# A change to a kernel

A Trainium2 kernel in raw Bass. Each change is traced through the code before it is run; then its result is given, and at the end why.

## The inputs

The reference program's inputs, by name, type and shape:

~~~text
x: float32 [8, 128, 256]
fside_S2_0: float32 [128]
ctx_2048: float32 [8, 128, 256]
L0_attn_Wq: float32 [256, 256]
L0_attn_bq: float32 [256]
L0_attn_Bq: float32 [16, 256]
L0_attn_Aq: float32 [256, 16]
L0_attn_Wk: float32 [256, 256]
L0_attn_bk: float32 [256]
L0_attn_Bk: float32 [16, 256]
L0_attn_Ak: float32 [256, 16]
L0_attn_Wv: float32 [256, 256]
L0_attn_bv: float32 [256]
L0_attn_Bv: float32 [16, 256]
L0_attn_Av: float32 [256, 16]
L0_attn_Wo: float32 [256, 256]
L0_attn_bo: float32 [256]
L0_attn_Bo: float32 [16, 256]
L0_attn_Ao: float32 [256, 16]
L0_xattn_k: float32 [16, 256]
L0_ffn_wg: float32 [256, 8]
L0_ffn_w1: float32 [8, 128, 256]
L0_ffn_w2: float32 [8, 256, 128]
~~~

## The kernel

This version passes the check below. Parts that the changes do not touch are left out, as marked.

~~~python
from contextlib import ExitStack
import concourse.bass as bass
from concourse import mybir
F32 = mybir.dt.float32
F32R = mybir.dt.float32r
I32 = mybir.dt.int32
ALU = mybir.AluOpType
ACT = mybir.ActivationFunctionType
AX = mybir.AxisListType
B = 8
S = 128
D = 256
C = D // 128
HEADS, HD = 16, 16
GH = 4
TILES = 2
CHUNKS = B * C
RANK = 16
LORA = 8.0 / RANK
SCALE = HD ** -0.5
NH = 16
CH = S // NH
E, TOP, HID = 8, 4, 128
EPS = 1e-5
ROOT_ONE, ROOT_MANY = 3, 4
MATS = 4
Q, K, V, O = range(MATS)
HALVES = 2
HB = B // HALVES
CONV_BUFS = 4
TOEP_SLOTS = CONV_BUFS
XT_BUFS = 4
EXPERT_BUFS = 4
HID_BUFS = 4
ROOT_AT, GUESS_AT = 7, 5
LAST_ROOT_AT, LAST_GUESS_AT = 4, 4
WHOLE = E - 3
WARM, WARM_ON = 6, 3
GROUP = 32
AHEAD = 2
FFN_W = C * E * HID + E * D
W_PARTS = 8
W_PART = FFN_W // W_PARTS
HMASK, IDENT, BLOCK, TRI, CONSTS = 0, 4, 132, 260, 324
def program(nc, x, xT, ctx_rows, ctx_cols, WT, lora_mats, bqk, bvo, skip_bias, toep, ffnT, wgT, consts, out):
    with ExitStack() as stack:
        def sb(name, shape, dt=F32):
            return stack.enter_context(nc.sbuf_tensor(name, shape, dt))
        def sem(name):
            return stack.enter_context(nc.semaphore(name))
# ... lines 51 to 62 left out
        ffn_hi = sb("ffn_hi", [128, FFN_W], F32R)
        ffn_lo = sb("ffn_lo", [128, FFN_W], F32R)
# ... lines 65 to 70 left out
        earlier = const_sb[:, TRI:TRI + E * E]
# ... lines 72 to 88 left out
        x2 = x_sb
        stats = sb("stats", [S, HB, 6])
        moments = sb("moments", [S, HB, 2])
        nw_h = sb("nw_h", [S, HB])
        nw_a = sb("nw_a", [S, HB])
        rstd = sb("rstd", [S, HB])
        logs = sb("logs", [S, HB])
        three_halves = sb("three_halves", [S, HB])
        minus_one = sb("minus_one", [S, HB])
        offset = sb("offset", [S, HB])
        final_offset = sb("final_offset", [S, 2])
        x1_offset = sb("x1_offset", [S, 1])
        vT = sb("vT", [128, B, C, S])
        skip_ctx = sb("skip_ctx", [S, B, D])
        gated = direct = skip_ctx
        z = sb("z", [128, 2, HB * C * CH * CH])
        mixT = vT
        x2T = kM[:].rearrange("p u c w s -> p u (c w s)")
        x2T_hi = sb("x2T_hi", [128, C, B * S], F32R)
        x2T_lo = sb("x2T_lo", [128, C, B * S], F32R)
# ... lines 109 to 119 left out
        hT_hi = sb("hT_hi", [HID, HID_BUFS, 2 * S], F32R)
        hT_lo = sb("hT_lo", [HID, HID_BUFS, 2 * S], F32R)
        final = x1
        bank = [stack.enter_context(nc.psum_tensor(f"bank{i}", [128, 512], F32)) for i in range(8)]
# ... lines 124 to 127 left out
        ps_hidden, ps_expert = bank[3:5], [*bank[0:3], bank[5]]
# ... lines 129 to 150 left out
        var_ready, logged, guessed, newton = sem("var_ready"), sem("logged"), sem("guessed"), sem("newton")
# ... lines 152 to 156 left out
        kv_ready, conv_done, z_ready, mixT_ready = sem("kv_ready"), sem("conv_done"), sem("z_ready"), sem("mixT_ready")
        mix_done, x2_summed, x2_ready = sem("mix_done"), sem("x2_summed"), sem("x2_ready")
        x2T_done, x2T_ready, gate_done, gating, gate_exp = (
            sem("x2T_done"), sem("x2T_ready"), sem("gate_done"),
            sem("gating"), sem("gate_exp"))
        gate_apart = sem("gate_apart")
        w_hi_ready, w_lo_ready, x2T_split, h_split, skip_ready = (
            sem("w_hi_ready"), sem("w_lo_ready"), sem("x2T_split"), sem("h_split"), sem("skip_ready"))
        h_done, h_ready, expert_done, combined = sem("h_done"), sem("h_ready"), sem("expert_done"), sem("combined")
        final_ready, last_ready, final_mean, final_at = sem("final_ready"), sem("last_ready"), sem("final_mean"), sem("final_at")
        def half(n):
            return slice(HB * n, HB * n + HB)
        def w1(t, c, e):
            return t[:, c * E * HID + e * HID:c * E * HID + (e + 1) * HID]
        def w2(t, e):
            return t[:, C * E * HID + e * D:C * E * HID + (e + 1) * D]
        block = stack.enter_context(nc.Block())
        @block.sync
        def _(sp):
            sp.dma_start(kv[0:2 * GROUP, 0], lora_mats[0:2 * GROUP]).then_inc(ld_lora[0], 16)
            sp.dma_start(w_sb[:, Q], WT[:, Q]).then_inc(ld_w[Q], 16)
            sp.dma_start(w_sb[:, K], WT[:, K]).then_inc(ld_w[K], 16)
            sp.dma_start(xT_sb[:, 0], xT[0]).then_inc(ld_xT[0], 16)
            sp.wait_ge(ld_w[K], 16)
            sp.dma_start(w_sb[:, V:], WT[:, V:]).then_inc(ld_w[2], 16)
            sp.dma_start(xT_sb[:, 1], xT[1]).then_inc(ld_xT[1], 16)
            sp.dma_start(const_sb[:, IDENT:], consts[:, IDENT:]).then_inc(ld_const, 16)
            sp.dma_start(bvo_sb[:], bvo.partition_broadcast(128)).then_inc(ld_bvo, 16)
            sp.dma_start(x_sb[:], x.rearrange("b s d -> s b d")).then_inc(ld_x, 16)
            for b in range(2, XT_BUFS):
                sp.dma_start(xT_sb[:, b], xT[b]).then_inc(ld_xT[b], 16)
            sp.dma_start(ctx_r[:], ctx_rows.rearrange("b s d -> s b d")).then_inc(ld_ctx_rows, 16)
            sp.dma_start(ffn_sb[:], ffnT[:, 0:FFN_W // 2]).then_inc(ld_ffn, 16)
            sp.dma_start(ctx_c[:], ctx_cols).then_inc(ld_ctx_cols, 16)
            for b in range(XT_BUFS, B):
                sp.wait_ge(v_done, b - XT_BUFS + 1)
                sp.dma_start(xT_sb[:, b % XT_BUFS], xT[b]).then_inc(ld_xT[b % XT_BUFS], 16)
            for u in range(TOEP_SLOTS):
                sp.dma_start(toep_sb[:, u], toep[u]).then_inc(ld_toep[u], 16)
            sp.dma_start(wg_sb[:], wgT).then_inc(ld_wg, 16)
            sp.wait_ge(w_lo_ready, W_PARTS // 2)
            sp.dma_start(ffn_sb[:], ffnT[:, FFN_W // 2:]).then_inc(ld_ffn, 16)
            for n in range(HALVES):
                with sp.Fori(TOEP_SLOTS if n == 0 else 0, NH - TOEP_SLOTS + 1, TOEP_SLOTS) as i:
                    for u in range(TOEP_SLOTS):
                        sp.wait_ge(conv_done, NH * n + i + u - TOEP_SLOTS + 1)
                        sp.dma_start(toep_sb[:, u], toep[bass.ds(i + u, 1)].rearrange("o p k m -> (o p) k m")
                                     ).then_inc(ld_toep[u], 16)
            for b in range(B - 2):
                sp.wait_ge(final_ready, b + 1)
                sp.dma_start(out[b], final[:, b]).then_inc(stored, 16)
            sp.wait_ge(last_ready, 1)
            sp.dma_start(out[B - 2], final[:, B - 2]).then_inc(stored, 16)
            sp.wait_ge(stored, 16 * B)
        @block.scalar
        def _(act):
# ... lines 213 to 216 left out
            def qk_out(m):
# ... lines 218 to 221 left out
                nc.scalar.activation(qT[:, b % 2, c], ps[:, 2 * at * S:(2 * at + 1) * S], ACT.Identity,
                                     bias=bq_scaled[:, c:c + 1], scale=SCALE).then_inc(qk_ready, 1)
                nc.scalar.activation(kT[:, b % 2, c], ps[:, (2 * at + 1) * S:(2 * at + 2) * S], ACT.Identity,
                                     bias=bqk_sb[:, K, c:c + 1]).then_inc(qk_ready, 1)
            def exp(n, t):
                b, c = n // C, n % C
# ... lines 228 to 240 left out
            def vT_out(b):
                act.wait_ge(vT_done, b + 1)
                nc.scalar.copy(vT[:, b].rearrange("p c s -> p (c s)"), ps_v[:, D:2 * D]).then_inc(vT_ready, 1)
            def log_variance(call, n, at=0):
                act.wait_ge(var_ready, call + 1)
                nc.scalar.activation(logs[:, at:at + n], nw_h[:, at:at + n], ACT.Ln, scale=-2.0).then_inc(logged, 1)
            def guess_root(call, n, at=0):
                act.wait_ge(logged, call + 1)
                nc.scalar.activation(rstd[:, at:at + n], logs[:, at:at + n], ACT.Exp, scale=-0.5).then_inc(guessed, 1)
            def weights_hi(part, second):
                nc.scalar.copy(ffn_hi[:, bass.ds(W_PART * part, W_PART)],
                               ffn_sb[:, bass.ds(W_PART * (part - W_PARTS // 2 * second), W_PART)]).then_inc(w_hi_ready, 1)
            nc.scalar.preload_act_table_set("natural_log_exp_and_others")
            act.wait_ge(warm_ready, 1)
# ... lines 255 to 302 left out
            def x2_norm(n):
                act.wait_ge(offset_ready if n == 0 else offset_here, 1)
                for q in range(HB):
                    nc.scalar.activation(x2[:, HB * n + q], x2[:, HB * n + q], ACT.Identity, bias=offset[:, q:q + 1],
                                         scale=rstd[:, q:q + 1]).then_inc(x2_ready, 1)
            def x2T_out(n):
                for q in range(2):
                    for t in (x2T, x2T_hi):
                        pair = 2 * n + q
                        act.wait_ge(x2T_done, pair + 1)
                        nc.scalar.copy(t[:].rearrange("p c (b s) -> p c b s", b=B)[:, :, 2 * pair:2 * pair + 2, :],
                                       ps_turn[q][:].rearrange("p (b c s) -> p c b s", b=2, c=C)).then_inc(x2T_ready, 1)
            def final_norm(p):
                act.wait_ge(final_at, p + 1)
                for u in range(2):
                    nc.scalar.activation(final[:, 2 * p + u], x2[:, 2 * p + u], ACT.Identity, bias=final_offset[:, u:u + 1],
                                         scale=rstd[:, u:u + 1]).then_inc(final_ready, 1)
            def gate_exponent(n):
                act.wait_ge(gating, GATING_OPS * n + GATE_SHIFTED)
                nc.scalar.activation(soft[:, half(n)], soft[:, half(n)], ACT.Exp).then_inc(gate_exp, 1)
            def relu(k, e, first=False):
                act.wait_ge(h_done, k + 1)
                if not first:
                    act.wait_ge(h_split, k - HID_BUFS + 1)
                    act.wait_ge(expert_done, k - HID_BUFS + 1)
                for t in (hT, hT_hi):
                    nc.scalar.activation(t[:, e % HID_BUFS], ps_hidden[e % 2][:, 0:2 * S], ACT.Relu).then_inc(h_ready, 1)
            x2_norm(0)
            x2T_out(0)
            for e in range(E):
                relu(e, e, e < HID_BUFS)
                if e == 1:
                    gate_exponent(0)
            relu(E, 0)
            log_variance(B + 1, HB)
            guess_root(B + 1, HB)
            relu(E + 1, 1)
            x2_norm(1)
            relu(E + 2, 2)
            relu(E + 3, 3)
            relu(E + 4, 4)
            x2T_out(1)
            log_variance(B + 2, 2)
            guess_root(B + 2, 2)
            for k in range(E + 5, E * B // 2):
                if k > 2 * E and k % E == (GUESS_AT if k < E * (B // 2 - 1) else LAST_GUESS_AT):
                    log_variance(B + 1 + k // E, 2)
                    guess_root(B + 1 + k // E, 2)
                relu(k, k % E)
                if k == 2 * E:
                    gate_exponent(1)
                if k % E == 1 and k > E + 1:
                    final_norm(k // E - 2)
            final_norm(B // 2 - 2)
            log_variance(B + B // 2 + 1, 2, 2)
            guess_root(B + B // 2 + 1, 2, 2)
            act.wait_ge(last_ready, 2)
            act.dma_start(out[B - 1], final[:, B - 1]).then_inc(stored, 16)
        @block.gpsimd
        def _(pool):
            nc.gpsimd.memset(vz[:], 0.0).then_inc(cleared, 1)
            nc.gpsimd.memset(three_halves[:], 1.5).then_inc(cleared, 1)
            nc.gpsimd.memset(minus_one[:], -1.0).then_inc(cleared, 1)
            def mask_keys(m):
                b, c = m // C, m % C
# ... lines 368 to 370 left out
                nc.gpsimd.tensor_tensor(
                    kM[:, b % 2, c], kT[:, b % 2, c].unsqueeze(1).to_broadcast([128, GH, S]),
                    head_mask.unsqueeze(2).to_broadcast([128, GH, S]), ALU.mult).then_inc(kM_ready, 1)
            def inverse_root(call):
                at = ROOT_ONE * call
                hv, a, y = nw_h[:, 0:1], nw_a[:, 0:1], rstd[:, 0:1]
                pool.wait_ge(guessed, call + 1)
                nc.gpsimd.tensor_tensor(a, y, y, ALU.mult).then_inc(newton, 1)
                pool.wait_ge(newton, at + 1)
                nc.gpsimd.tensor_scalar(a, a, hv, 1.5, ALU.mult, ALU.add).then_inc(newton, 1)
                pool.wait_ge(newton, at + 2)
                nc.gpsimd.tensor_tensor(y, y, a, ALU.mult).then_inc(newton, 1)
            def inverse_roots(call, at, n):
                hv, a, y = nw_h[:, 0:n], nw_a[:, 0:n], rstd[:, 0:n]
                pool.wait_ge(guessed, call + 1)
                nc.gpsimd.tensor_tensor(a, y, y, ALU.mult).then_inc(newton, 1)
                pool.wait_ge(newton, at + 1)
                nc.gpsimd.tensor_tensor(a, a, hv, ALU.mult).then_inc(newton, 1)
                pool.wait_ge(newton, at + 2)
                nc.gpsimd.tensor_tensor(a, a, three_halves[:, 0:n], ALU.add).then_inc(newton, 1)
                pool.wait_ge(newton, at + 3)
                nc.gpsimd.tensor_tensor(y, y, a, ALU.mult).then_inc(newton, 1)
            def row_offset():
                pool.wait_ge(newton, ROOT_ONE * B + ROOT_MANY)
                nc.gpsimd.tensor_tensor(offset[:], moments[:, :, 0], rstd[:], ALU.mult).then_inc(offset_mult, 1)
                pool.wait_ge(offset_mult, 1)
                nc.gpsimd.tensor_tensor(offset[:], offset[:], minus_one[:], ALU.mult).then_inc(offset_ready, 1)
            def base(b, slot):
                pool.wait_ge(direct_ready, b + 1)
                nc.gpsimd.tensor_tensor(x1[:, b], x1_now[:, slot], direct[:, b], ALU.add).then_inc(base_ready, 1)
            def products(n, h, slot, first=False):
                k = NH * n + h
                if not first:
# ... lines 404 to 411 left out
            def with_bias(b):
                nc.gpsimd.tensor_tensor(x_sb[:, b], x_sb[:, b], bvo_sb[:, 1], ALU.add).then_inc(xb_ready, 1)
            def skip_rows(b):
                nc.gpsimd.tensor_scalar(skip_ctx[:, b], ctx_r[:, b], skip_sb[:, 0:1], None, ALU.mult).then_inc(skip_ready, 1)
            def gate_direct(b, slot):
                pool.wait_ge(skip_ready, b + 1)
                pool.wait_ge(x1_ready, b + 1)
                nc.gpsimd.tensor_tensor(gated[:, b], x1_now[:, slot], skip_ctx[:, b], ALU.mult).then_inc(gated_ready, 1)
            def weights_lo(part, second):
                pool.wait_ge(w_hi_ready, part + 1)
# ... lines 422 to 460 left out
            def x1_offset_here(b):
                pool.wait_ge(newton, ROOT_ONE * (b + 1))
                nc.gpsimd.tensor_scalar(x1_offset[:], moments[:, 0, 0:1], rstd[:, 0:1], -1.0, ALU.mult, ALU.mult
                                        ).then_inc(x1_offset_ready, 1)
# ... lines 465 to 495 left out
                products(1, NH - CONV_BUFS + u, u)
            weights_lo(W_PARTS - 1, 1)
            def split_x2T(pair):
                pool.wait_ge(x2T_ready, 2 * pair + 2)
                at = lambda t: t[:, :, 2 * S * pair:2 * S * (pair + 1)]
                nc.gpsimd.tensor_tensor(at(x2T_lo), at(x2T), at(x2T_hi).bitcast(F32), ALU.subtract).then_inc(x2T_split, 1)
            def split_hidden(k, e, first=False):
                pool.wait_ge(h_ready, 2 * k + 2)
                if not first:
                    pool.wait_ge(expert_done, k - HID_BUFS + 1)
                u = e % HID_BUFS
                nc.gpsimd.tensor_tensor(hT_lo[:, u], hT[:, u], hT_hi[:, u].bitcast(F32), ALU.subtract).then_inc(h_split, 1)
            def gates_apart(n):
                every_pair = [S, HB, E, E]
                theirs = gate[:, half(n)].unsqueeze(2).to_broadcast(every_pair)
                own = gate[:, half(n)].unsqueeze(3).to_broadcast(every_pair)
                pool.wait_ge(gating, GATING_OPS * n + 1)
                nc.gpsimd.tensor_tensor(apart[:, half(n)].rearrange("p b (e f) -> p b e f", e=E), theirs, own, ALU.subtract
                                        ).then_inc(gate_apart, 1)
            def final_offsets(p):
                pool.wait_ge(newton, ROOT_ONE * B + ROOT_MANY * (p + 2))
                if p > 0:
                    pool.wait_ge(final_ready, 2 * p)
                nc.gpsimd.tensor_tensor(final_offset[:], moments[:, 0:2, 0], rstd[:, 0:2], ALU.mult).then_inc(final_mean, 1)
                pool.wait_ge(final_mean, p + 1)
                nc.gpsimd.tensor_tensor(final_offset[:], final_offset[:], minus_one[:, 0:2], ALU.mult).then_inc(final_at, 1)
            split_x2T(0)
            split_x2T(1)
            gates_apart(0)
            for e in range(E):
                split_hidden(e, e, e < HID_BUFS)
            split_hidden(E, 0)
            split_hidden(E + 1, 1)
            split_hidden(E + 2, 2)
            split_hidden(E + 3, 3)
            split_hidden(E + 4, 4)
            split_x2T(2)
            split_hidden(E + 5, 5)
            split_x2T(3)
            for k in range(E + 6, E * B // 2):
                split_hidden(k, k % E)
                if k == E + 7:
                    gates_apart(1)
                p = k // E
                if k % E == (ROOT_AT if p < B // 2 - 1 else LAST_ROOT_AT):
                    inverse_roots(B + 1 + p, ROOT_ONE * B + ROOT_MANY * p, 2)
                    final_offsets(p - 1)
        @block.vector
        def _(dve):
            def row(t, b):
                return t[:, bass.ds(b, 1), :].rearrange("p o d -> p (o d)")
            def statistics(rows, at=0):
                n = len(rows)
                dve.drain()
                for u, r in enumerate(rows):
                    nc.vector.bn_stats(stats[:, at + u], r)
                variances(n, at)
            def variances(n, at=0):
                cols = slice(at, at + n)
                dve.drain()
                for u in range(n):
                    nc.vector.bn_aggr(moments[:, at + u], stats[:, at + u])
                dve.drain()
                nc.vector.tensor_scalar(nw_h[:, cols], moments[:, cols, 1], EPS, -0.5, ALU.add, ALU.mult
                                        ).then_inc(var_ready, 1)
            def root_here(call, n, at=0):
                done = 3 * (call > B + 1)
                hv, a, y = nw_h[:, at:at + n], nw_a[:, at:at + n], rstd[:, at:at + n]
                dve.wait_ge(guessed, call + 1)
                nc.vector.tensor_tensor(a, y, y, ALU.mult).then_inc(rooted, 1)
                dve.wait_ge(rooted, done + 1)
                nc.vector.tensor_tensor(a, a, hv, ALU.mult).then_inc(rooted, 1)
                dve.wait_ge(rooted, done + 2)
                nc.vector.scalar_tensor_tensor(out=y, in0=a, scalar=1.5, in1=y, op0=ALU.add, op1=ALU.mult).then_inc(rooted, 1)
                dve.wait_ge(rooted, done + 3)
            def layernorm(rows, outs, ready, at=0):
                for u, (r, o) in enumerate(zip(rows, outs)):
                    nc.vector.tensor_scalar(o, r, moments[:, at + u, 0:1], rstd[:, at + u:at + u + 1], ALU.subtract,
                                            ALU.mult).then_inc(ready, 1)
            def x1_norm(b):
                dve.wait_ge(newton, ROOT_ONE * (b + 1))
                if b >= 2:
                    dve.wait_ge(base_ready, b - 1)
                layernorm([x1[:, b]], [x1_now[:, b % 2]], x1_ready)
# ... lines 580 to 592 left out
            def row_bound(n, t):
# ... lines 594 to 597 left out
                nc.vector.tensor_reduce(bound[:, c, t], ps_heads[c][t][:].rearrange("p (h k) -> p h k", h=GH), AX.X,
                                        ALU.max, negate=True).then_inc(bound_ready, 1)
            def inverse(b):
                dve.wait_ge(probs_ready, 2 * C * (b + 1))
# ... lines 602 to 611 left out
            def inv_out(b):
                dve.wait_ge(inv_turned, b + 1)
                nc.vector.tensor_copy(invT[:], ps_attn[:, D:2 * D]).then_inc(invT_ready, 1)
# ... lines 615 to 751 left out
            def issue(ins):
                ins.then_inc(gating, 1)
            def settled(n, count):
                dve.wait_ge(gating, GATING_OPS * n + count)
            def gate_order(n):
                h = half(n)
                dve.wait_ge(gate_done, n + 1)
                parts = ps_gates[n][:, 0:HB * 2 * E].rearrange("p (b t e) -> p b t e", b=HB, t=2)
                issue(nc.vector.tensor_reduce(gate[:, h], parts.rearrange("p b t e -> p b e t"), AX.X, ALU.add))
                settled(n, 1)
                issue(nc.vector.tensor_reduce(top[:, h], gate[:, h], AX.X, ALU.max))
                settled(n, 2)
                issue(nc.vector.tensor_tensor(soft[:, h], gate[:, h], top[:, h].unsqueeze(2).to_broadcast(full),
                                              ALU.subtract))
            def gate_rank(n):
                h = half(n)
                dve.wait_ge(gate_apart, n + 1)
                issue(nc.vector.scalar_tensor_tensor(out=ties[:, h], in0=apart[:, h], scalar=0.0,
                                                     in1=earlier.unsqueeze(1).to_broadcast([S, HB, E * E]),
                                                     op0=ALU.is_equal, op1=ALU.mult))
                settled(n, 4)
                issue(nc.vector.scalar_tensor_tensor(out=above[:, h], in0=apart[:, h], scalar=0.0, in1=ties[:, h],
                                                     op0=ALU.is_gt, op1=ALU.add))
                settled(n, 5)
                issue(nc.vector.tensor_reduce(rank[:, h], above[:, h].rearrange("p b (e f) -> p b e f", e=E), AX.X, ALU.add))
            def gate_soft(n):
                h = half(n)
                settled(n, 6)
                issue(nc.vector.tensor_scalar(chosen[:, h], rank[:, h], float(TOP), None, ALU.is_lt))
                dve.wait_ge(gate_exp, n + 1)
                issue(nc.vector.scalar_tensor_tensor(out=soft[:, h], in0=rank[:, h], scalar=float(TOP), in1=soft[:, h],
                                                     op0=ALU.is_lt, op1=ALU.mult))
                settled(n, 8)
                issue(nc.vector.tensor_reduce(total[:, h], soft[:, h], AX.X, ALU.add))
                settled(n, 9)
                issue(nc.vector.reciprocal(total[:, h], total[:, h]))
            def gate_weight(n):
                h = half(n)
                settled(n, 10)
                issue(nc.vector.tensor_tensor(soft[:, h], soft[:, h], total[:, h].unsqueeze(2).to_broadcast(full), ALU.mult))
                settled(n, 11)
                issue(nc.vector.scalar_tensor_tensor(out=weight[:, h], in0=soft[:, h], scalar=1.0, in1=soft[:, h],
                                                     op0=ALU.add, op1=ALU.subtract))
                settled(n, 12)
                issue(nc.vector.tensor_tensor(weight[:, h], weight[:, h], chosen[:, h], ALU.mult))
                settled(n, 13)
            def combine(p, e, first=False):
                k = E * p + e
                dve.wait_ge(expert_done, k + 1)
                for u in range(2):
                    if not first:
                        dve.wait_ge(combined, 2 * k + u - 1)
                    nc.vector.scalar_tensor_tensor(
                        out=row(x2, 2 * p + u), in0=ps_expert[e % EXPERT_BUFS][:, u * D:(u + 1) * D],
                        scalar=row(weight, 2 * p + u)[:, e:e + 1], in1=row(x2, 2 * p + u),
                        op0=ALU.mult, op1=ALU.add).then_inc(combined, 1)
            gate_order(0)
            x2_sum(2)
            x2_sum(3)
            gate_rank(0)
            gate_soft(0)
            nc.vector.bn_stats(stats[:, 0], x2[:, HB])
            gate_weight(0)
            nc.vector.bn_stats(stats[:, 1], x2[:, HB + 1])
            for e in range(E):
                combine(0, e, e == 0)
                if e < 2:
                    nc.vector.bn_stats(stats[:, e + 2], x2[:, HB + e + 2])
                if e == 2:
                    variances(HB)
                if e == 4:
                    root_here(B + 1, HB)
                    nc.vector.scalar_tensor_tensor(out=offset[:], in0=moments[:, :, 0], scalar=-1.0, in1=rstd[:],
                                                   op0=ALU.mult, op1=ALU.mult).then_inc(offset_here, 1)
            dve.wait_ge(x2_ready, B)
            statistics([x2[:, 0], x2[:, 1]])
            for e in range(6):
                combine(1, e)
            gate_order(1)
            combine(1, 6)
            gate_rank(1)
            combine(1, 7)
            gate_soft(1)
            gate_weight(1)
            for p in range(2, B // 2):
                for e in range(E if p < B // 2 - 1 else WHOLE):
                    combine(p, e)
                    if e == 0:
                        dve.wait_ge(final_at, p - 1)
                        statistics([x2[:, 2 * p - 2], x2[:, 2 * p - 1]])
            def combine_batch(e, u):
                k = E * (B // 2 - 1) + e
                b = B - 2 + u
                dve.wait_ge(expert_done, k + 1 + e - WHOLE + u)
                dve.wait_ge(combined, 2 * k - 1 + u)
                nc.vector.scalar_tensor_tensor(
                    out=x2[:, b], in0=ps_by_batch[e - WHOLE][u][:, 0:D], scalar=weight[:, b, e:e + 1], in1=x2[:, b],
                    op0=ALU.mult, op1=ALU.add).then_inc(combined, 1)
            def batch_stats(u):
                dve.wait_ge(combined, E * B - 1 + u)
                nc.vector.bn_stats(stats[:, 2 + u], x2[:, B - 2 + u])
            for e in range(WHOLE, E - 1):
                combine_batch(e, 0)
                combine_batch(e, 1)
            combine_batch(E - 1, 0)
            batch_stats(0)
            combine_batch(E - 1, 1)
            batch_stats(1)
            variances(2, at=2)
            root_here(B + B // 2 + 1, 2, at=2)
            layernorm([x2[:, B - 2], x2[:, B - 1]], [final[:, B - 2], final[:, B - 1]], last_ready, 2)
        @block.tensor
        def _(pe):
            mm = nc.tensor.matmul
            turn_block = nc.tensor.transpose
            pe.wait_ge(warm_ready, 1)
            def warming(count):
                for _ in range(count):
                    mm(bank[0][:, 0:S], warm[:], warm[:], start=True, stop=True)
            def lora():
                for ready in ld_lora:
                    pe.wait_ge(ready, 16)
                for c in range(C):
                    for m in range(MATS):
                        last = mm(ps_lora[m][:, c * D:(c + 1) * D], lora_sb[m][:, c * 128:(c + 1) * 128],
                                  lora_sb[m][:, D:2 * D], start=True, stop=True)
                last.then_inc(lora_done, 1)
            def project_qk(m):
                b, c = m // C, m % C
# ... lines 881 to 887 left out
                for mat in (Q, K):
                    if m == 0:
                        pe.wait_ge(w_ready, mat + 1)
                    for d in range(C):
                        last = mm(ps[:, (2 * at + mat) * S:(2 * at + mat + 1) * S], w_sb[:, mat, d, c * 128:(c + 1) * 128],
                                  xT_sb[:, b % XT_BUFS, d], start=(d == 0), stop=(d == C - 1))
                last.then_inc(qk_done, 1)
            def project_v(b):
                if b > 0:
# ... lines 897 to 899 left out
                for d in range(C):
                    last = mm(ps_v[:, 0:D], xT_sb[:, b % XT_BUFS, d], w_sb[:, V, d], start=(d == 0), stop=(d == C - 1))
                last.then_inc(v_done, 1)
            def scores(n):
                b, c = n // C, n % C
# ... lines 905 to 912 left out
                for t in range(TILES):
                    rows = slice(64 * t, 64 * t + 64)
                    mm(ps_heads[c][t][:], qT[rows, b % 2, c], kM[rows, b % 2, c].rearrange("p w s -> p (w s)"), start=True,
                       stop=True).then_inc(scores_done, 1)
            def turn(n, t):
                c = n % C
                pe.wait_ge(probs_ready, 2 * n + t + 1)
                for r in range(GH):
                    last = turn_block(ps_heads[c][t][:, r * S:(r + 1) * S], probs[:, c, t, r * S:(r + 1) * S], ident)
                last.then_inc(turned_done, 1)
            def weigh(n):
                b, c = n // C, n % C
# ... lines 925 to 1038 left out
            def turn_mix(pair):
                for b in (2 * pair, 2 * pair + 1):
                    for c in range(C):
                        at = (b % 2) * D + c * 128
                        last = turn_block(ps_turn[b // 2 % 2][:, at:at + 128], mixT[:, b, c], ident)
                last.then_inc(mix_done, 1)
            def turn_x2(n):
                for b in range(HB * n, HB * n + HB):
                    pe.wait_ge(x2_ready, b + 1)
                    for c in range(C):
                        at = (b % 2) * D + c * 128
                        last = turn_block(ps_turn[b // 2 % 2][:, at:at + 128], x2[:, b, c * 128:(c + 1) * 128], ident)
                    if b % 2:
                        last.then_inc(x2T_done, 1)
            def gate_rows(n, first, count):
                pe.wait_ge(wg_lo_ready, 1)
                pe.wait_ge(x2T_split, 2 * n + (first + count) // 2)
                for q in range(first, first + count):
                    tokens = slice((HB * n + q) * S, (HB * n + q + 1) * S)
                    at = 2 * E * q
                    whole = lambda c, start, stop: mm(ps_gates[n][:, at:at + 2 * E], x2T_hi[:, c, tokens],
                                                      wg_parts[:, c].rearrange("p t e -> p (t e)"), start=start, stop=stop)
                    whole(0, True, False)
                    for c in range(C):
                        mm(ps_gates[n][:, at:at + E], x2T_lo[:, c, tokens], wg_parts[:, c, 0], start=False, stop=False)
                    last = whole(1, False, True)
                if first + count == HB:
                    last.then_inc(gate_done, 1)
            for u in range(CONV_BUFS):
                convolve(NH + u, u)
# ... lines 1069 to 1076 left out
            for u in range(CONV_BUFS):
                convolve(2 * NH - CONV_BUFS + u, u)
                if u == 1:
                    turn_x2(0)
            def passes(out, hi, lo, rhs_hi, rhs_lo, start, stop):
                mm(out, lo, rhs_hi, start=start, stop=False)
                mm(out, hi, rhs_lo, start=False, stop=False)
                return mm(out, hi, rhs_hi, start=False, stop=stop)
            def hidden(p, e, first=False):
                k = E * p + e
                if e == 0:
                    pe.wait_ge(x2T_split, p + 1)
                if not first:
                    pe.wait_ge(h_ready, 2 * k - 2)
                for c in range(C):
                    at = lambda t: t[:, c, bass.ds(2 * S * p, 2 * S)]
                    last = passes(ps_hidden[e % 2][:, 0:2 * S], w1(ffn_hi, c, e), w1(ffn_lo, c, e), at(x2T_hi), at(x2T_lo),
                                  c == 0, c == C - 1)
                last.then_inc(h_done, 1)
            def expert(p, e, first=False):
                k = E * p + e
                pe.wait_ge(h_split, k + 1)
                if not first:
                    pe.wait_ge(combined, 2 * (k - EXPERT_BUFS) + 2)
                for u in range(2):
                    at = lambda t: t[:, e % HID_BUFS, u * S:(u + 1) * S]
                    last = passes(ps_expert[e % EXPERT_BUFS][:, u * D:(u + 1) * D], at(hT_hi), at(hT_lo), w2(ffn_hi, e),
                                  w2(ffn_lo, e), True, True)
                last.then_inc(expert_done, 1)
            pe.wait_ge(w_lo_ready, W_PARTS)
            hidden(0, 0, True)
            hidden(0, 1, True)
            pe.wait_ge(z_ready, 2 * NH - CONV_BUFS + 1)
            gate_rows(0, 0, HB)
            pe.wait_ge(mixT_ready, 2 * NH)
            pe.wait_ge(x2T_ready, 4)
            turn_mix(B // 4)
            turn_mix(B // 4 + 1)
            pe.wait_ge(z_ready, 2 * NH)
            def hidden_and_expert(p, e, first=False, last=False):
                if not last or e + AHEAD < E:
                    hidden(p + (e + AHEAD) // E, (e + AHEAD) % E)
                expert(p + e // E, e % E, first)
            for e in range(E + 2):
                if e == 3:
                    pe.wait_ge(gating, 1)
                hidden_and_expert(0, e, e < EXPERT_BUFS)
            for e in range(2, E + 2):
                hidden(1 + (e + AHEAD) // E, (e + AHEAD) % E)
                if e == 6:
                    gate_rows(1, 2, 2)
                expert(1 + e // E, e % E)
                if e == 2:
                    turn_x2(1)
                if e == 5:
                    gate_rows(1, 0, 2)
            for e in range(2, E + 2):
                hidden_and_expert(2, e)
            for e in range(2, WHOLE):
                hidden_and_expert(B // 2 - 1, e, last=True)
            def expert_by_batch(e):
                k = E * (B // 2 - 1) + e
                pe.wait_ge(h_split, k + 1)
                pe.wait_ge(combined, 2 * (k - EXPERT_BUFS) + 2)
                for u in range(2):
                    rows = lambda t: t[:, e % HID_BUFS, u * S:(u + 1) * S]
                    passes(ps_by_batch[e - WHOLE][u][:, 0:D], rows(hT_hi), rows(hT_lo), w2(ffn_hi, e), w2(ffn_lo, e), True,
                           True).then_inc(expert_done, 1)
            pe.wait_ge(x2T_ready, 8)
            pe.wait_ge(gating, GATING_OPS + 1)
            hidden(B // 2 - 1, E - 1)
            pe.wait_ge(h_ready, E * B - 2)
            for e in range(WHOLE, E):
                expert_by_batch(e)
CLEARED = 3
GATE_SHIFTED = 3
GATING_OPS = 13
INS = ["x", "xT", "ctx_rows", "ctx_cols", "WT", "lora_mats", "bqk", "bvo", "skip_bias", "toep", "ffnT", "wgT",
       "consts"]
def kernel(**inputs):
# ... lines 1157 to 1197 left out
    args = [nc.dram_tensor(f"in_{n}", arrays[f"in_{n}"].shape, mybir.dt.from_np(arrays[f"in_{n}"].dtype),
                           kind="ExternalInput").ap() for n in INS]
    out = nc.dram_tensor("out", (B, S, D), F32, kind="ExternalOutput").ap()
# ... lines 1201 to 1204 left out
~~~

## The check

Each version is built for the chip and then run in the instruction-level simulator with its race detector on. The run must end, and the outputs must be finite and agree with the reference within bounds. A version can fail by a data race, a semaphore race, a deadlock, NaN or inf, wrong values, a read of memory that it has not written, or a refusal by the build. The simulator fills memory that was never written with NaN and refuses most reads of bytes that still belong to an earlier tile.

## Change 1, to the kernel above

~~~diff
--- before.py
+++ after.py
@@ -32,12 +32,15 @@
 XT_BUFS = 4
 EXPERT_BUFS = 4
 HID_BUFS = 4
-ROOT_AT, GUESS_AT = 7, 5
+ROOT_AT, GUESS_AT = 7, 6
 LAST_ROOT_AT, LAST_GUESS_AT = 4, 4
 WHOLE = E - 3
 WARM, WARM_ON = 6, 3
 GROUP = 32
 AHEAD = 2
+UNITS = E * B // 2
+PAIRED = UNITS // HALVES
+NARROW = 2
 FFN_W = C * E * HID + E * D
 W_PARTS = 8
 W_PART = FFN_W // W_PARTS
@@ -96,7 +99,7 @@
         three_halves = sb("three_halves", [S, HB])
         minus_one = sb("minus_one", [S, HB])
         offset = sb("offset", [S, HB])
-        final_offset = sb("final_offset", [S, 2])
+        final_offset = sb("final_offset", [S, HB])
         x1_offset = sb("x1_offset", [S, 1])
         vT = sb("vT", [128, B, C, S])
         skip_ctx = sb("skip_ctx", [S, B, D])
@@ -170,6 +173,16 @@
             return t[:, c * E * HID + e * HID:c * E * HID + (e + 1) * HID]
         def w2(t, e):
             return t[:, C * E * HID + e * D:C * E * HID + (e + 1) * D]
+        def unit(k):
+            return (k % 2, k // 2) if k < PAIRED else (k // E, k % E)
+        def hidden_part(k):
+            p, e = unit(k)
+            at = 2 * S * p if k < PAIRED else 0
+            return ps_hidden[e % 2][:, at:at + 2 * S]
+        def hidden_count(k):
+            if k < 2 * NARROW:
+                return 1 + k // 2 + NARROW * (k % 2)
+            return NARROW + 1 + k // 2 if k < PAIRED else NARROW + PAIRED // 2 + 1 + k - PAIRED
         block = stack.enter_context(nc.Block())
         @block.sync
         def _(sp):
@@ -312,50 +325,55 @@
                         act.wait_ge(x2T_done, pair + 1)
                         nc.scalar.copy(t[:].rearrange("p c (b s) -> p c b s", b=B)[:, :, 2 * pair:2 * pair + 2, :],
                                        ps_turn[q][:].rearrange("p (b c s) -> p c b s", b=2, c=C)).then_inc(x2T_ready, 1)
-            def final_norm(p):
-                act.wait_ge(final_at, p + 1)
-                for u in range(2):
-                    nc.scalar.activation(final[:, 2 * p + u], x2[:, 2 * p + u], ACT.Identity, bias=final_offset[:, u:u + 1],
-                                         scale=rstd[:, u:u + 1]).then_inc(final_ready, 1)
+            def final_norm(call, first, count, at=0):
+                act.wait_ge(final_at, call + 1)
+                for u in range(count):
+                    nc.scalar.activation(final[:, first + u], x2[:, first + u], ACT.Identity,
+                                         bias=final_offset[:, at + u:at + u + 1], scale=rstd[:, at + u:at + u + 1]
+                                         ).then_inc(final_ready, 1)
             def gate_exponent(n):
                 act.wait_ge(gating, GATING_OPS * n + GATE_SHIFTED)
                 nc.scalar.activation(soft[:, half(n)], soft[:, half(n)], ACT.Exp).then_inc(gate_exp, 1)
-            def relu(k, e, first=False):
-                act.wait_ge(h_done, k + 1)
-                if not first:
+            def relu(k):
+                act.wait_ge(h_done, hidden_count(k))
+                if k >= HID_BUFS:
                     act.wait_ge(h_split, k - HID_BUFS + 1)
                     act.wait_ge(expert_done, k - HID_BUFS + 1)
                 for t in (hT, hT_hi):
-                    nc.scalar.activation(t[:, e % HID_BUFS], ps_hidden[e % 2][:, 0:2 * S], ACT.Relu).then_inc(h_ready, 1)
+                    nc.scalar.activation(t[:, k % HID_BUFS], hidden_part(k), ACT.Relu).then_inc(h_ready, 1)
             x2_norm(0)
             x2T_out(0)
-            for e in range(E):
-                relu(e, e, e < HID_BUFS)
-                if e == 1:
-                    gate_exponent(0)
-            relu(E, 0)
+            relu(0)
+            relu(2)
+            gate_exponent(0)
+            relu(1)
+            relu(3)
+            for k in range(4, E + 1):
+                relu(k)
             log_variance(B + 1, HB)
             guess_root(B + 1, HB)
-            relu(E + 1, 1)
+            relu(E + 1)
             x2_norm(1)
-            relu(E + 2, 2)
-            relu(E + 3, 3)
-            relu(E + 4, 4)
+            for k in range(E + 2, E + 6):
+                relu(k)
             x2T_out(1)
-            log_variance(B + 2, 2)
-            guess_root(B + 2, 2)
-            for k in range(E + 5, E * B // 2):
-                if k > 2 * E and k % E == (GUESS_AT if k < E * (B // 2 - 1) else LAST_GUESS_AT):
-                    log_variance(B + 1 + k // E, 2)
-                    guess_root(B + 1 + k // E, 2)
-                relu(k, k % E)
-                if k == 2 * E:
+            for k in range(E + 6, UNITS):
+                if k == PAIRED + GUESS_AT:
+                    log_variance(B + 2, HB)
+                    guess_root(B + 2, HB)
+                if k == PAIRED + E + LAST_GUESS_AT:
+                    log_variance(B + 3, 2)
+                    guess_root(B + 3, 2)
+                relu(k)
+                if k == PAIRED:
                     gate_exponent(1)
-                if k % E == 1 and k > E + 1:
-                    final_norm(k // E - 2)
-            final_norm(B // 2 - 2)
-            log_variance(B + B // 2 + 1, 2, 2)
-            guess_root(B + B // 2 + 1, 2, 2)
+                if k == PAIRED + E + 1:
+                    final_norm(0, 0, 2)
+                if k == PAIRED + E + 2:
+                    final_norm(0, 2, 2, 2)
+            final_norm(1, HB, 2)
+            log_variance(B + 4, 2, 2)
+            guess_root(B + 4, 2, 2)
             act.wait_ge(last_ready, 2)
             act.dma_start(out[B - 1], final[:, B - 1]).then_inc(stored, 16)
         @block.gpsimd
@@ -499,11 +517,11 @@
                 pool.wait_ge(x2T_ready, 2 * pair + 2)
                 at = lambda t: t[:, :, 2 * S * pair:2 * S * (pair + 1)]
                 nc.gpsimd.tensor_tensor(at(x2T_lo), at(x2T), at(x2T_hi).bitcast(F32), ALU.subtract).then_inc(x2T_split, 1)
-            def split_hidden(k, e, first=False):
-                pool.wait_ge(h_ready, 2 * k + 2)
-                if not first:
+            def split_hidden(k):
+                pool.wait_ge(h_ready, 2 * (2 * NARROW if 0 < k < 2 * NARROW - 1 else k + 1))
+                if k >= HID_BUFS:
                     pool.wait_ge(expert_done, k - HID_BUFS + 1)
-                u = e % HID_BUFS
+                u = k % HID_BUFS
                 nc.gpsimd.tensor_tensor(hT_lo[:, u], hT[:, u], hT_hi[:, u].bitcast(F32), ALU.subtract).then_inc(h_split, 1)
             def gates_apart(n):
                 every_pair = [S, HB, E, E]
@@ -512,34 +530,34 @@
                 pool.wait_ge(gating, GATING_OPS * n + 1)
                 nc.gpsimd.tensor_tensor(apart[:, half(n)].rearrange("p b (e f) -> p b e f", e=E), theirs, own, ALU.subtract
                                         ).then_inc(gate_apart, 1)
-            def final_offsets(p):
-                pool.wait_ge(newton, ROOT_ONE * B + ROOT_MANY * (p + 2))
-                if p > 0:
-                    pool.wait_ge(final_ready, 2 * p)
-                nc.gpsimd.tensor_tensor(final_offset[:], moments[:, 0:2, 0], rstd[:, 0:2], ALU.mult).then_inc(final_mean, 1)
-                pool.wait_ge(final_mean, p + 1)
-                nc.gpsimd.tensor_tensor(final_offset[:], final_offset[:], minus_one[:, 0:2], ALU.mult).then_inc(final_at, 1)
+            def final_offsets(call, n):
+                pool.wait_ge(newton, ROOT_ONE * B + ROOT_MANY * (call + 2))
+                if call > 0:
+                    pool.wait_ge(final_ready, HB)
+                nc.gpsimd.tensor_tensor(final_offset[:, 0:n], moments[:, 0:n, 0], rstd[:, 0:n], ALU.mult
+                                        ).then_inc(final_mean, 1)
+                pool.wait_ge(final_mean, call + 1)
+                nc.gpsimd.tensor_tensor(final_offset[:, 0:n], final_offset[:, 0:n], minus_one[:, 0:n], ALU.mult
+                                        ).then_inc(final_at, 1)
             split_x2T(0)
             split_x2T(1)
             gates_apart(0)
-            for e in range(E):
-                split_hidden(e, e, e < HID_BUFS)
-            split_hidden(E, 0)
-            split_hidden(E + 1, 1)
-            split_hidden(E + 2, 2)
-            split_hidden(E + 3, 3)
-            split_hidden(E + 4, 4)
+            for k in (0, 2, 1, 3):
+                split_hidden(k)
+            for k in range(4, E + 6):
+                split_hidden(k)
             split_x2T(2)
-            split_hidden(E + 5, 5)
             split_x2T(3)
-            for k in range(E + 6, E * B // 2):
-                split_hidden(k, k % E)
-                if k == E + 7:
+            for k in range(E + 6, UNITS):
+                split_hidden(k)
+                if k == PAIRED - 1:
                     gates_apart(1)
-                p = k // E
-                if k % E == (ROOT_AT if p < B // 2 - 1 else LAST_ROOT_AT):
-                    inverse_roots(B + 1 + p, ROOT_ONE * B + ROOT_MANY * p, 2)
-                    final_offsets(p - 1)
+                if k == PAIRED + ROOT_AT:
+                    inverse_roots(B + 2, ROOT_ONE * B + ROOT_MANY, HB)
+                    final_offsets(0, HB)
+                if k == PAIRED + E + LAST_ROOT_AT:
+                    inverse_roots(B + 3, ROOT_ONE * B + 2 * ROOT_MANY, 2)
+                    final_offsets(1, 2)
         @block.vector
         def _(dve):
             def row(t, b):
@@ -795,14 +813,15 @@
                 settled(n, 12)
                 issue(nc.vector.tensor_tensor(weight[:, h], weight[:, h], chosen[:, h], ALU.mult))
                 settled(n, 13)
-            def combine(p, e, first=False):
-                k = E * p + e
+            def combine(k):
+                p, e = unit(k)
+                since = 2 if k < PAIRED else 1
                 dve.wait_ge(expert_done, k + 1)
                 for u in range(2):
-                    if not first:
-                        dve.wait_ge(combined, 2 * k + u - 1)
+                    if k >= 2:
+                        dve.wait_ge(combined, 2 * (k - since) + u + 1)
                     nc.vector.scalar_tensor_tensor(
-                        out=row(x2, 2 * p + u), in0=ps_expert[e % EXPERT_BUFS][:, u * D:(u + 1) * D],
+                        out=row(x2, 2 * p + u), in0=ps_expert[k % EXPERT_BUFS][:, u * D:(u + 1) * D],
                         scalar=row(weight, 2 * p + u)[:, e:e + 1], in1=row(x2, 2 * p + u),
                         op0=ALU.mult, op1=ALU.add).then_inc(combined, 1)
             gate_order(0)
@@ -813,32 +832,41 @@
             nc.vector.bn_stats(stats[:, 0], x2[:, HB])
             gate_weight(0)
             nc.vector.bn_stats(stats[:, 1], x2[:, HB + 1])
-            for e in range(E):
-                combine(0, e, e == 0)
-                if e < 2:
-                    nc.vector.bn_stats(stats[:, e + 2], x2[:, HB + e + 2])
-                if e == 2:
+            for k in range(E):
+                combine(k)
+                if k < 2:
+                    nc.vector.bn_stats(stats[:, k + 2], x2[:, HB + k + 2])
+                if k == 2:
                     variances(HB)
-                if e == 4:
+                if k == 4:
                     root_here(B + 1, HB)
                     nc.vector.scalar_tensor_tensor(out=offset[:], in0=moments[:, :, 0], scalar=-1.0, in1=rstd[:],
                                                    op0=ALU.mult, op1=ALU.mult).then_inc(offset_here, 1)
-            dve.wait_ge(x2_ready, B)
-            statistics([x2[:, 0], x2[:, 1]])
-            for e in range(6):
-                combine(1, e)
+            for k in range(E, E + 6):
+                combine(k)
             gate_order(1)
-            combine(1, 6)
+            combine(E + 6)
             gate_rank(1)
-            combine(1, 7)
+            combine(E + 7)
             gate_soft(1)
             gate_weight(1)
-            for p in range(2, B // 2):
-                for e in range(E if p < B // 2 - 1 else WHOLE):
-                    combine(p, e)
-                    if e == 0:
-                        dve.wait_ge(final_at, p - 1)
-                        statistics([x2[:, 2 * p - 2], x2[:, 2 * p - 1]])
+            dve.wait_ge(x2_ready, B)
+            combine(PAIRED)
+            for b in range(2):
+                dve.wait_ge(combined, 2 * (PAIRED - 2) + b + 1)
+                nc.vector.bn_stats(stats[:, b], x2[:, b])
+            combine(PAIRED + 1)
+            for b in range(2, HB):
+                dve.wait_ge(combined, 2 * (PAIRED - 2) + b + 1)
+                nc.vector.bn_stats(stats[:, b], x2[:, b])
+            combine(PAIRED + 2)
+            variances(HB)
+            for k in range(PAIRED + 3, PAIRED + E + 1):
+                combine(k)
+            dve.wait_ge(final_at, 1)
+            statistics([x2[:, HB], x2[:, HB + 1]])
+            for k in range(PAIRED + E + 1, PAIRED + E + WHOLE):
+                combine(k)
             def combine_batch(e, u):
                 k = E * (B // 2 - 1) + e
                 b = B - 2 + u
@@ -858,7 +886,7 @@
             combine_batch(E - 1, 1)
             batch_stats(1)
             variances(2, at=2)
-            root_here(B + B // 2 + 1, 2, at=2)
+            root_here(B + 4, 2, at=2)
             layernorm([x2[:, B - 2], x2[:, B - 1]], [final[:, B - 2], final[:, B - 1]], last_ready, 2)
         @block.tensor
         def _(pe):
@@ -1082,30 +1110,37 @@
                 mm(out, lo, rhs_hi, start=start, stop=False)
                 mm(out, hi, rhs_lo, start=False, stop=False)
                 return mm(out, hi, rhs_hi, start=False, stop=stop)
-            def hidden(p, e, first=False):
-                k = E * p + e
-                if e == 0:
-                    pe.wait_ge(x2T_split, p + 1)
-                if not first:
-                    pe.wait_ge(h_ready, 2 * k - 2)
+            def first_layer(out, e, tokens):
                 for c in range(C):
-                    at = lambda t: t[:, c, bass.ds(2 * S * p, 2 * S)]
-                    last = passes(ps_hidden[e % 2][:, 0:2 * S], w1(ffn_hi, c, e), w1(ffn_lo, c, e), at(x2T_hi), at(x2T_lo),
+                    last = passes(out, w1(ffn_hi, c, e), w1(ffn_lo, c, e), x2T_hi[:, c, tokens], x2T_lo[:, c, tokens],
                                   c == 0, c == C - 1)
                 last.then_inc(h_done, 1)
-            def expert(p, e, first=False):
-                k = E * p + e
-                pe.wait_ge(h_split, k + 1)
-                if not first:
+            def hidden_both(e):
+                pe.wait_ge(h_ready, 6 if e == 2 else 4 * (e - 1))
+                first_layer(ps_hidden[e % 2][:], e, slice(0, HB * S))
+            def hidden(k):
+                p, e = unit(k)
+                if k >= PAIRED:
+                    if e == 0:
+                        pe.wait_ge(x2T_split, p + 1)
+                    pe.wait_ge(h_ready, 2 * k - 4 if k == PAIRED else 2 * k - 2)
+                elif k % 2:
+                    pe.wait_ge(h_ready, k + 1)
+                first_layer(hidden_part(k), e, slice(2 * S * p, 2 * S * (p + 1)))
+            def expert(k):
+                p, e = unit(k)
+                pe.wait_ge(h_split, 3 if k == 1 else k + 1)
+                if k >= EXPERT_BUFS:
                     pe.wait_ge(combined, 2 * (k - EXPERT_BUFS) + 2)
                 for u in range(2):
-                    at = lambda t: t[:, e % HID_BUFS, u * S:(u + 1) * S]
-                    last = passes(ps_expert[e % EXPERT_BUFS][:, u * D:(u + 1) * D], at(hT_hi), at(hT_lo), w2(ffn_hi, e),
+                    at = lambda t: t[:, k % HID_BUFS, u * S:(u + 1) * S]
+                    last = passes(ps_expert[k % EXPERT_BUFS][:, u * D:(u + 1) * D], at(hT_hi), at(hT_lo), w2(ffn_hi, e),
                                   w2(ffn_lo, e), True, True)
                 last.then_inc(expert_done, 1)
             pe.wait_ge(w_lo_ready, W_PARTS)
-            hidden(0, 0, True)
-            hidden(0, 1, True)
+            pe.wait_ge(x2T_split, 1)
+            hidden(0)
+            hidden(2)
             pe.wait_ge(z_ready, 2 * NH - CONV_BUFS + 1)
             gate_rows(0, 0, HB)
             pe.wait_ge(mixT_ready, 2 * NH)
@@ -1113,27 +1148,29 @@
             turn_mix(B // 4)
             turn_mix(B // 4 + 1)
             pe.wait_ge(z_ready, 2 * NH)
-            def hidden_and_expert(p, e, first=False, last=False):
-                if not last or e + AHEAD < E:
-                    hidden(p + (e + AHEAD) // E, (e + AHEAD) % E)
-                expert(p + e // E, e % E, first)
-            for e in range(E + 2):
-                if e == 3:
-                    pe.wait_ge(gating, 1)
-                hidden_and_expert(0, e, e < EXPERT_BUFS)
-            for e in range(2, E + 2):
-                hidden(1 + (e + AHEAD) // E, (e + AHEAD) % E)
-                if e == 6:
-                    gate_rows(1, 2, 2)
-                expert(1 + e // E, e % E)
-                if e == 2:
+            hidden(1)
+            hidden(3)
+            expert(0)
+            hidden_both(2)
+            expert(1)
+            expert(2)
+            pe.wait_ge(gating, 1)
+            expert(3)
+            for e in range(2, E - 1):
+                hidden_both(e + 1)
+                expert(2 * e)
+                if e == 5:
                     turn_x2(1)
-                if e == 5:
-                    gate_rows(1, 0, 2)
-            for e in range(2, E + 2):
-                hidden_and_expert(2, e)
-            for e in range(2, WHOLE):
-                hidden_and_expert(B // 2 - 1, e, last=True)
+                expert(2 * e + 1)
+            gate_rows(1, 0, 2)
+            hidden(PAIRED)
+            gate_rows(1, 2, 2)
+            expert(PAIRED - 2)
+            hidden(PAIRED + 1)
+            expert(PAIRED - 1)
+            for k in range(PAIRED, PAIRED + E + WHOLE):
+                hidden(k + AHEAD)
+                expert(k)
             def expert_by_batch(e):
                 k = E * (B // 2 - 1) + e
                 pe.wait_ge(h_split, k + 1)
@@ -1144,8 +1181,8 @@
                            True).then_inc(expert_done, 1)
             pe.wait_ge(x2T_ready, 8)
             pe.wait_ge(gating, GATING_OPS + 1)
-            hidden(B // 2 - 1, E - 1)
-            pe.wait_ge(h_ready, E * B - 2)
+            hidden(UNITS - 1)
+            pe.wait_ge(h_ready, 2 * UNITS - 2)
             for e in range(WHOLE, E):
                 expert_by_batch(e)
 CLEARED = 3
~~~

### Trace

1. Hunks in order.
 - Constants: GUESS_AT becomes 6; UNITS=32, PAIRED=16, NARROW=2 are new.
 - `final_offset` widens to [S, 4].
 - New `unit`, `hidden_part`, `hidden_count` decide pair/expert, columns of banks 3 and 4, and the `h_done` count.
 - ACT: `final_norm` takes ranges; `relu` takes k; order 0,2,1,3,4...; roots at k=22 and 28; `final_norm` after 25, 26 and at the end.
 - Pool: `split_hidden` order 0,2,1,3,...; x2T pairs 2 and 3 split after unit 13; roots after 23 and 28.
 - DVE: `combine(k)`; statistics of batches 0..3 move behind units 16 and 17; `variances(HB)` after 18.
 - PE: `hidden_both`, `hidden(k)`, `expert(k)`, a new issue order.

2. Do the `h_done` counts match PE order? PE issues `hidden(0)`, `hidden(2)`, `hidden(1)`, `hidden(3)`, `hidden_both(2..7)`, `hidden(16)`. These are counts 1, 2, 3, 4, 5..10, 11. `hidden_count` gives k=0→1, 2→2, 1→3, 3→4, 4 and 5→5, 14 and 15→10, 16→11, 31→26. All agree.

3. PSUM reuse of banks 3 and 4. ACT raises `h_ready` to 2 (unit 0), 4 (unit 2), 6 (unit 1), 8 (unit 3), then 2k+2.
 - `hidden(1)` writes bank 3 columns 256:512 after `h_ready` 2, so unit 0's read is over. `start=True` clears bits across that bank, but unit 0's group is complete and already read.
 - `hidden(3)` waits 4: unit 2's read of bank 4 is over.
 - `hidden_both(2)` waits 6: units 0 and 1 are read from bank 3. e=3 waits 8, e=4 waits 12 (units 4 and 5), e=7 waits 24 (units 10 and 11).
 - `hidden(16)` waits 28: units 12 and 13. `hidden(17)` waits 32: units 14 and 15. `hidden(31)` waits 60: unit 29, bank 4.
 The output of `hidden_both` is 512 fp32, exactly one bank; the moving operand of 512 columns is at the limit in the Trainium skill's TensorE page. Legal and ordered.

4. Are pair 1's columns ready for `hidden(1)` and `hidden_both`? `gate_rows(0, 0, HB)` waits `x2T_split` 2 earlier on PE. `hidden(0)` and `hidden(2)` use pair 0, guarded by `x2T_split` 1. `hidden(16)` waits 3, `hidden(24)` waits 4.

5. Slots of hT. Pool raises `h_split`: unit 0→1, 2→2, 1→3, 3→4. Suspicion: `relu(5)` overwrites slot 1 after only `h_split` 2, which is unit 2, not unit 1. Its other wait is `expert_done` 2, and `expert(1)` waits `h_split` 3, so the split of unit 1 is finished transitively. `relu(6)` needs 3, which includes unit 2. `expert(2)` waits 3, fine. Splits of 2 and 1 both wait `h_ready` 8, covering both relus; split 0 waits 2. `split_hidden(4)` waits `expert_done` 1 before hT_lo slot 0. Closed.

6. Start-up cycle? Split 2 needs `relu(3)`, which needs `hidden(3)`, which needs `h_ready` 4. `gate_exponent(0)` sits between `relu(2)` and `relu(1)` and needs gating 3, hence gate_done 1, which PE issues before `hidden(1)`. PE's `expert(0)` needs only split 0. No loop.

7. Middle of the schedule. ACT: relu 8, log and guess B+1, relu 9, `x2_norm(1)`, relu 10..13, `x2T_out(1)`, relu 14. DVE's `root_here(B+1)` follows `combine(4)`, needing `expert(4)`; PE gives it before `hidden_both(4)`. `turn_x2(1)` comes after `expert(10)` and needs x2_ready 8, set before relu 10. relu 13 needs h_done 9 (`hidden_both(6)`) and `expert(9)`, both before the turn. Pool splits 13, then pairs 2 and 3. PE reaches `gate_rows(1, 0, 2)` after `expert(13)`, which needs split 13 and no later one. `expert(14)` needs h_split 15: relu 14 follows `x2T_out(1)`, whose turns are done. `hidden(17)` needs relu 15, which needs `expert(11)`. No cycle.

8. Gates of half 1. `gate_order(1)` follows `combine(13)` and needs gate_done 2, issued before `expert(14)`. `gates_apart(1)` comes after split 15; `gate_exponent(1)` after relu 16, which needs `expert(12)`. `expert(3)` keeps its gating 1 wait. The bank of `ps_gates` is declared in a left-out line; the waits on `x2T_split` 3 and 4, and the late gating 14 wait, remain in front of their users.

9. DVE combines. For k<16 rows recur every two units; the wait is 2(k-2)+u+1: k=2 waits 1 and 2, k=15 waits 27 and 28, the exact previous update of the row. k=16 starts rows 4 and 5 after x2_ready 8; k=17 waits 33 and 34, unit 16. `combine_batch(5, u)` waits 57+u, unit 28's update. ps_expert reuse: `expert(k)` waits combined 2(k-4)+2, and DVE combines in k order. `weight` of half 1 is settled before `combine(16)`.

10. Statistics of rows 0..3. Waits are 29 and 30 (unit 14), then 31 and 32 (unit 15): the last updates of each row. `variances` drains before `bn_aggr`, making var_ready 11. Then `statistics` of rows 4 and 5 gives 12 and the last call 13. ACT's calls B+2, B+3, B+4 wait 11, 12, 13; guessed follows. `root_here(B + 4)` waits 13 and rooted from 3. Counts agree.

11. Roots. newton stands at 28 after the first half's earlier root; `inverse_roots(B+2, 28, HB)` takes it to 32, and `final_offsets(0)` waits 32. The second starts at 32 and ends at 36, awaited by call 1. ACT's guess at k=22 needs DVE past `combine(18)`, which needs `expert(18)`; relu 18, which PE's `hidden(20)` waits for, precedes, so `hidden(20)` does not starve. Pool stops after split 23 with the guess already due.

12. Reuse of moments, nw_h, rstd and final_offset. DVE waits final_at 1 before rewriting moments and nw_h 0:2, so Pool's reads are over; it comes after `combine(24)`, so unit 23 has finished rows 4 and 5, and `drain` orders it. ACT rewrites rstd 0:2 at k=28, after its own `final_norm` reads at 25: `guess_root` first waits `logged` 12, raised by ACT's Ln activation issued behind those reads. Pool's second call waits final_ready 4, met by 2+2, before writing final_offset. moments, stats and nw_a columns 2:4 are free to DVE since final_at 1; rstd 2:4 is rewritten by ACT, then by DVE after guessed 13.

13. The tail. `expert(k)` runs 16..28 with hidden to 30, then `hidden(31)`; `expert_by_batch` takes 29..31. final_ready totals 6, matching SP's six stores; rows rise 0..5. `final_norm(1, HB, 2)` waits final_at 2, set after split 28 without needing later ACT work.

14. Weighing. No count is off and no cycle appears. The riskiest new access is `relu(5)` over slot 1, closed by `pe.wait_ge(h_split, 3 if k == 1 else k + 1)` behind `expert_done`; next are the wide writes to banks 3 and 4, closed by `6 if e == 2 else 4 * (e - 1)`. A residual risk is the unseen bank aliases. The forecast is a pass.

Verdict before the run: it passes the check (chance of passing: 88 in 100).

### Result

The version passed the check. It also gave the right result on a Trainium2 chip.

## Why change 1 passed

A near version failed with a data race:

~~~text
PsumBankConflict: PSUM bank conflict (core 0): PE WRITE(bank3) and the earlier Activation READ(bank3) both use PSUM bank 3, partitions 0-31, and nothing orders them: the earlier instruction is Activation instruction #230 and engine PE is only synchronized with Activation instructions through #228.
Prior Instruction I-540 : ACT Activation out=[dt.float32r@hT_hi_set:[[1024, 128], [1, 256]]] in=[dt.float32@bank3_set:[[512, 128], [1, 256]], 0, 1, 0] func=ActivationFunctionType.Relu  update:S[h_ready]++1
[cut]
~~~

From that version to this one:

~~~diff
--- before.py
+++ after.py
@@ -1117,5 +1117,5 @@
                 last.then_inc(h_done, 1)
             def hidden_both(e):
-                pe.wait_ge(h_ready, 4 * (e - 1))
+                pe.wait_ge(h_ready, 6 if e == 2 else 4 * (e - 1))
                 first_layer(ps_hidden[e % 2][:], e, slice(0, HB * S))
             def hidden(k):
@@ -1125,4 +1125,6 @@
                         pe.wait_ge(x2T_split, p + 1)
                     pe.wait_ge(h_ready, 2 * k - 4 if k == PAIRED else 2 * k - 2)
+                elif k % 2:
+                    pe.wait_ge(h_ready, k + 1)
                 first_layer(hidden_part(k), e, slice(2 * S * p, 2 * S * (p + 1)))
             def expert(k):
~~~

The easiest break is reuse of banks 3 and 4. `hidden_part` puts units 0 and 1 in the two column ranges of bank 3, and units 2 and 3 in bank 4. PE therefore writes `hidden(1)` into the bank that ACT reads in `relu(0)`. Disjoint columns do not help: the Trainium skill's PSUM page says that two engines on one bank and quadrant at once collide, whatever the columns.

Here `elif k % 2:` with `pe.wait_ge(h_ready, k + 1)` makes `hidden(1)` wait for 2, both activations of unit 0, and `hidden(3)` wait for 4, unit 2 as well. `6 if e == 2` makes `hidden_both(2)` wait for unit 1, third in ACT's order 0, 2, 1, 3.

The near version lacked these lines. Its message names a PE write to bank3 against Activation #230, a Relu that reads 256 columns from the bank's start into `hT_hi` and increments `h_ready`, with PE synchronized only through #228. That read is likely the second activation of `relu(0)`, and the write likely `hidden(1)`; the message does not print the PE instruction. Its `hidden_both(2)` waited for only 4, which leaves unit 1's read uncovered; that second gap was not run by itself.

The trace in hindsight. The forecast was right. Step 3 decided it: `h_ready` 2 before `hidden(1)`, 4 before `hidden(3)` and 6 before `hidden_both(2)`, with unit 1 third in ACT's order. The near version fails where those waits are absent. Step 14 ranked `relu(5)` over slot 1 first and the wide bank writes second, while the near run points at the narrow write to bank 3. The pass settles, for the simulator, the doubt about unseen bank aliases in steps 8 and 14. Step 8 leaned on the left-out declaration of `ps_gates`, and the starting `newton` value 28 in step 11 on the printed wait in `row_offset`, since the earlier calls are left out. The chip's right result is a separate observation.

To carry over. When a change places two units' outputs in one PSUM bank and reorders the units, check each matmul's wait against the reader's actual issue order for every earlier read of that bank, disjoint columns included.
